# A change to a kernel

A Trainium2 kernel in raw Bass for eight cores. Each change is traced through the code before it is run; then its result is given, and at the end why.

## The inputs

From the reference program:

~~~python
kernel_name = 'mk_sandwich_d1_jaxref_1024_f8de48'
def setup_inputs(seed: int = 0):
    np.random.seed(seed)
    _w = jnp.asarray
    def _L0_attn_setup():
        import math
        import jax, jax.numpy as jnp
        import numpy as np
        NUM_HEAD = 16
        BLOCK_SIZE = 2048
        def get_slopes(n):
            def pow2(n):
                start = 2 ** (-2 ** (-(math.log2(n) - 3)))
                return [start * start ** i for i in range(n)]
            if math.log2(n).is_integer():
                return pow2(n)
            c = 2 ** math.floor(math.log2(n))
            return pow2(c) + get_slopes(2 * c)[0::2][:n - c]
        key = jax.random.key(seed)
        ks = jax.random.split(key, 5)
        B, T, C = (4, 2048, 1024)
        x = jax.random.normal(ks[0], (B, T, C), dtype=jnp.float32)
        Wq = 0.02 * jax.random.normal(ks[1], (C, C), dtype=jnp.float32)
        Wk = 0.02 * jax.random.normal(ks[2], (C, C), dtype=jnp.float32)
        Wv = 0.02 * jax.random.normal(ks[3], (C, C), dtype=jnp.float32)
        Wo = 0.02 * jax.random.normal(ks[4], (C, C), dtype=jnp.float32)
        return {'x': x, 'Wq': Wq, 'Wk': Wk, 'Wv': Wv, 'Wo': Wo}
    _L0_attn_in = _L0_attn_setup()
    def _L0_ffn_setup():
        import jax, jax.numpy as jnp
        import numpy as np
        E = 8
        TOP_K = 2
        LN_EPS = 1e-05
        def _layernorm(x, g, b):
            mu = jnp.mean(x, axis=-1, keepdims=True)
            var = jnp.var(x, axis=-1, keepdims=True)
            return (x - mu) * jax.lax.rsqrt(var + LN_EPS) * g + b
        key = jax.random.key(seed)
        ks = jax.random.split(key, 4)
        B, T, H, HF = (4, 2048, 1024, 2048)
        s_in = 1.0 / np.sqrt(H)
        s_hid = 1.0 / np.sqrt(HF)
        return {'x': jax.random.normal(ks[0], (B, T, H), dtype=jnp.float32), 'ln_g': jnp.ones((H,), dtype=jnp.float32), 'ln_b': jnp.zeros((H,), dtype=jnp.float32), 'rW': jax.random.normal(ks[1], (H, E), dtype=jnp.float32) * s_in, 'rb': jnp.zeros((E,), dtype=jnp.float32), 'W1': jax.random.normal(ks[2], (E, H, HF), dtype=jnp.float32) * s_in, 'b1': jnp.zeros((E, HF), dtype=jnp.float32), 'W2': jax.random.normal(ks[3], (E, HF, H), dtype=jnp.float32) * s_hid, 'b2': jnp.zeros((E, H), dtype=jnp.float32)}
    _L0_ffn_in = _L0_ffn_setup()
    _d = {
        "L0_attn_x": _L0_attn_in["x"],
        "L0_attn_Wq": _L0_attn_in["Wq"],
        "L0_attn_Wk": _L0_attn_in["Wk"],
        "L0_attn_Wv": _L0_attn_in["Wv"],
        "L0_attn_Wo": _L0_attn_in["Wo"],
        "L0_ffn_ln_g": _L0_ffn_in["ln_g"],
        "L0_ffn_ln_b": _L0_ffn_in["ln_b"],
        "L0_ffn_rW": _L0_ffn_in["rW"],
        "L0_ffn_rb": _L0_ffn_in["rb"],
        "L0_ffn_W1": _L0_ffn_in["W1"],
        "L0_ffn_b1": _L0_ffn_in["b1"],
        "L0_ffn_W2": _L0_ffn_in["W2"],
        "L0_ffn_b2": _L0_ffn_in["b2"],
    }
    _x0 = _d["L0_attn_x"]
    _d["L0_attn_x"] = jax.random.normal(jax.random.fold_in(jax.random.key(seed), 1), (8, 2048, 1024), dtype=_x0.dtype)
    del _x0
    return _d
~~~

## The kernel

This version passes the check below. Parts that the changes do not touch are left out, as marked.

~~~python
import math
import contextlib
import numpy as np
import concourse.bass as bass
import concourse.mybir as mybir
from concourse.bass_utils import run_bass_kernel_spmd
F32 = mybir.dt.float32
BF16 = mybir.dt.bfloat16
I32 = mybir.dt.int32
AF = mybir.ActivationFunctionType
ALU = mybir.AluOpType
AX = mybir.AxisListType.X
C = 1024
NH = 16
E = 8
HF = 2048
EPS = 1e-5
T = 2048
NC4 = 4
NPL = 23
BSZ = 256
TABR = 7 * 2048 + NPL * BSZ
SPARE = 256
KB = 1024
GRP = []
# ... lines 26 to 30 left out
NST = _f
NIT = NST + 2
NG = len(GRP)
STEP = [(g, kb) for g in range(NG) for kb in range(GRP[g][3])]
SUBW = [128, 256] + [512] * 6
PLN = 3
def _slopes(n):
    start = 2 ** (-(2 ** (-(math.log2(n) - 3))))
    return [start * start ** i for i in range(n)]
def _mask_counts():
    cnt, n = {}, 0
    for s, (g, kb) in enumerate(STEP):
        if kb >= 4 * GRP[g][0]:
            n += 1
            cnt[s] = n
    return cnt
class Plan:
    def __init__(self):
# ... lines 49 to 59 left out
        for g in range(NG):
# ... lines 61 to 73 left out
            for j, it in enumerate(its):
# ... lines 75 to 78 left out
                for (k, i, npart) in mine:
# ... lines 80 to 82 left out
                    if i == npart - 1:
                        self.end[it].append(self.num[k])
                        if k[0] == "O" and k[2] == 1:
                            o = k[1]
                            for nm, dl in (("sa", 1), ("r1", 3), ("x1", 4), ("sx", 5), ("r2", 7), ("u", 8), ("z", 9)):
                                self.pos[nm].setdefault(it + dl, []).append(o)
                            due.append([it + 11, ("Z", o)])
                        if k[0] == "X" and k[1] >= 5:
                            t = k[1]
                            for nm, dl in (("lns", -5), ("lnr", -3), ("lnz", -2)):
                                self.pos[nm].setdefault(max(it + dl, 0), []).append(t)
        assert not due, due
    def add(self, k):
        self.num[k] = len(self.unit)
        self.unit.append(k)
    def whole(self, it, k):
        self.add(k)
        npart = 4 if k[0] in "QKVO" else 1
        for i in range(npart):
            self.at[it].append((self.num[k], i, npart))
        self.end[it].append(self.num[k])
    def special(self, it, due):
        for d in sorted(due):
            if d[0] <= it:
                due.remove(d)
                kind, o = d[1]
                self.whole(it, d[1])
                if kind == "Z":
                    due.append([it + 3, ("R", o)])
                if kind == "R":
                    self.pos["e2"].setdefault(it + 2, []).append(o)
                    due.append([it + 3, ("P", o)])
                return
    def spread(self, c, p):
        o0 = 4 * (c - 1)
        t0 = 4 * (c + 1)
        if c == 0:
            return {0: [("V", t, 1) for t in range(4)] + [("X", 4)], 1: [("X", 5), ("V", 4, 0)],
                    2: [("X", 6), ("V", 4, 1)], 3: [("X", 7), ("V", 5, 0)], 4: [("V", 5, 1), ("V", 6, 0)],
                    5: [("V", 6, 1)], 6: [("V", 7, 0)], 7: [("V", 7, 1)]}[p]
        if c < 3:
            return {0: [("X", t0)],
                    1: [("X", t0 + 1), ("O", o0, 0), ("O", o0, 1)],
                    2: [("X", t0 + 2), ("V", t0, 0), ("V", t0, 1)],
# ... lines 127 to 131 left out
        if p in (1, 2, 4, 5):
            i = {1: 0, 2: 1, 4: 2, 5: 3}[p]
            return [("O", o0 + i, 0), ("O", o0 + i, 1)]
        return []
def build_core_program():
    nc = bass.Bass("TRN2", target_bir_lowering=False)
    def din(name, shape, dt):
        return nc.dram_tensor(name, shape, dt, kind="ExternalInput").ap()
    def dscr(name, shape, dt):
        return nc.dram_tensor(name, shape, dt, kind="Internal").ap()
# ... lines 142 to 156 left out
    y_out = nc.dram_tensor("y", [T, C], F32, kind="ExternalOutput").ap()
# ... lines 158 to 163 left out
    U = pl.unit
    N = pl.num
    MK = _mask_counts()
    slope = _slopes(NH)
    BLK = [p // 2 + (12 if p % 2 else 0) for p in range(NPL)]
    es = contextlib.ExitStack()
    with es:
        arena = es.enter_context(nc.sbuf_tensor("arena", [128, 208 * KB - 256], mybir.dt.uint8))
        base = nc.lookup_mloc(arena).addr
        def vt(name, shape, dt, off):
            return nc.alloc_sbuf_tensor_at(name, shape, dt, offset=base + off)
        WQ = vt("WQ", [128, 8192], BF16, 0)
        WK = vt("WK", [128, 8192], BF16, 16 * KB)
        WV = vt("WV", [128, 8192], BF16, 32 * KB)
        z1T = [vt("z1Ta", [128, 4096], BF16, 48 * KB), vt("z1Tb", [128, 4096], BF16, 56 * KB)]
        kT = vt("kT", [128, 16384], BF16, 64 * KB)
        VS = vt("VS", [128, 16384], BF16, 96 * KB)
        FS = vt("FS", [128, 1024], BF16, 128 * KB)
        WO = vt("WO", [128, 8192], BF16, 132 * KB)
# ... lines 183 to 193 left out
        CB = 204 * KB
# ... lines 195 to 213 left out
        tzT = [vt("tzT%d" % i, [128, 1024], BF16, (104 + 2 * i) * KB) for i in range(4)]
        tst = vt("tst", [128, 128], F32, 112 * KB)
        trs = vt("trs", [128, 512], F32, 113 * KB)
        tpos = vt("tpos", [128, 8], I32, 115 * KB)
        tdat = vt("tdat", [128, 16], F32, 115 * KB + 64)
        xsc = vt("xsc", [128, 1024], F32, 116 * KB)
        W1s = [vt("W1a", [128, 16384], BF16, 0), vt("W1b", [128, 16384], BF16, 64 * KB)]
        W2s = [vt("W2a", [128, 16384], BF16, 32 * KB), vt("W2b", [128, 16384], BF16, 96 * KB)]
        yb = [vt("yb%d" % i, [128, 2048], F32, (132 + 8 * i) * KB) for i in range(2)]
        hT = vt("hT", [128, 4096], BF16, 148 * KB)
        b2s = [vt("b2a", [128, 1024], F32, 156 * KB), vt("b2b", [128, 1024], F32, 160 * KB)]
        zg = [vt("zg%d" % i, [128, 2048], BF16, (164 + 4 * i) * KB) for i in range(3)]
        zT = [vt("zTa", [128, 2048], BF16, 176 * KB), vt("zTb", [128, 2048], BF16, 180 * KB)]
        b1s = [vt("b1s%d" % i, [128, 16], F32, 186 * KB + 64 * i) for i in range(3)]
        lst = [vt("lst%d" % i, [128, 4], F32, 187 * KB + 32 * i) for i in range(6)]
        toki = [vt("toki%d" % i, [128, 2], I32, 188 * KB + 32 * i) for i in range(6)]
        idx = vt("idx", [128, 7 * NPL], I32, 189 * KB)
        fst = vt("fst", [128, 16 * 20], F32, 190 * KB)
        x1f = vt("x1f", [128, 16384], F32, 64 * KB)
        accf = vt("accf", [128, 16384], F32, 0)
        ident = bfc[:, 0:128]
        ones = bfc[:, 128:256]
        cmask = bfc[:, 256:384]
        rev = cst[:, 0:8]
        kcst = cst[:, 8:16]
        bidx = cst[:, 16:16 + NPL]
        pcol = cst[:, 40:41]
        gcol = cst[:, 41:49]
        bcol = cst[:, 49:57]
        rbrow = cst[:, 57:65]
        tokf = cst[:, 65:81]
        PB = [es.enter_context(nc.psum_tensor("pb%d" % i, [128, 512], F32)) for i in range(8)]
        def pbf(i):
            return PB[i][:, :].bitcast(BF16)
        def ap(t, off, dims):
            a = t if isinstance(t, bass.AP) else t[:, :]
            return bass.AP(tensor=a.tensor, offset=a.offset + off, ap=[a.ap[0]] + dims)
        def sem(name):
            return es.enter_context(nc.semaphore(name))
        s_c, s_c2, s_small = sem("s_c"), sem("s_c2"), sem("s_small")
        s_init = sem("s_init")
        s_xh = [sem("s_xh%d" % i) for i in range(4)]
        s_x, s_st, s_rq, s_z1 = sem("s_x"), sem("s_st"), sem("s_rq"), sem("s_z1")
        s_wq, s_wk = [sem("s_wq%d" % i) for i in range(8)], [sem("s_wk%d" % i) for i in range(8)]
        s_wv, s_wo = [sem("s_wv0"), sem("s_wv1")], sem("s_wo")
        s_fu = sem("s_fu")
        s_f = [sem("s_f0"), sem("s_f1")]
        s_sc, s_ex, s_mk, s_pv = sem("s_sc"), sem("s_ex"), sem("s_mk"), sem("s_pv")
        s_dn, s_nm, s_rc, s_at = sem("s_dn"), sem("s_nm"), sem("s_rc"), sem("s_at")
        s_sa, s_r1, s_x1, s_sx, s_r2, s_u, s_z = (sem("s_sa"), sem("s_r1"), sem("s_x1"), sem("s_sx"), sem("s_r2"),
                                                  sem("s_u"), sem("s_z"))
        s_x0, s_x1s, s_us, s_zs = sem("s_x0"), sem("s_x1s"), sem("s_us"), sem("s_zs")
        s_m, s_d, s_e2, s_ps = sem("s_m"), sem("s_d"), sem("s_e2"), sem("s_ps")
        s_tab, s_ttab = [sem("s_tab0"), sem("s_tab1")], sem("s_ttab")
        s_dd = sem("s_dd")
        s_tx0 = [sem("s_tx0%d" % i) for i in range(4)]
        s_to, s_tsa, s_ta, s_tx, s_tsx, s_tr2, s_tu, s_tz_ = (sem("s_to"), sem("s_tsa"), sem("s_ta"), sem("s_tx"),
                                                             sem("s_tsx"), sem("s_tr2"), sem("s_tu"), sem("s_tz"))
        s_tzt, s_tze, s_trt, s_tlg, s_tm, s_td, s_te2, s_tp, s_tps = (
            sem("s_tzt"), sem("s_tze"), sem("s_trt"), sem("s_tlg"), sem("s_tm"), sem("s_td"), sem("s_te2"),
            sem("s_tp"), sem("s_tps"))
        s_idx = sem("s_idx")
        s_wf = [[sem("s_wf%d_%d" % (h, q)) for q in range(8)] for h in range(2)]
        s_ls = [sem("s_ls%d" % i) for i in range(6)]
        s_li = sem("s_li")
        s_zg = [sem("s_zg%d" % i) for i in range(3)]
        s_b1 = [sem("s_b1%d" % i) for i in range(3)]
        s_b2 = [sem("s_b20"), sem("s_b21")]
        s_t, s_te, s_h, s_ge, s_m2, s_ye, s_y, s_ad = (sem("s_t"), sem("s_te"), sem("s_h"), sem("s_ge"), sem("s_m2"),
                                                       sem("s_ye"), sem("s_y"), sem("s_ad"))
        s_x1l = [sem("s_x1l%d" % i) for i in range(4)]
        s_al = [sem("s_al%d" % i) for i in range(8)]
        s_fs, s_fr, s_fo, s_yo = sem("s_fs"), sem("s_fr"), sem("s_fo"), sem("s_yo")
        def evacuated(e, n):
            e.wait_ge(s_f[n % 2], n // 2 + 1)
        def off0(s):
            g, kb = STEP[s]
            return max(0, kb - 4 * GRP[g][0]) * 128
        block = es.enter_context(nc.Block())
        @block.sync
        def _(e):
            e.dma_start(out=xh[0][:, :], in_=x_in[0:128, :]).then_inc(s_xh[0], 16)
            e.dma_start(out=cst[:, :], in_=cst_in).then_inc(s_c, 16)
            e.dma_start(out=bfc[:, :], in_=bfc_in).then_inc(s_c, 16)
            for t in range(1, 4):
                e.dma_start(out=xh[t][:, :], in_=x_in[t * 128:(t + 1) * 128, :]).then_inc(s_xh[t], 16)
            e.dma_start(out=FS[:, :], in_=f_in).then_inc(s_c2, 16)
            e.dma_start(out=rwf[:, :], in_=rw_in).then_inc(s_c2, 16)
            e.dma_start(out=xr[:, :], in_=x_in[512:640, :]).then_inc(s_x, 16)
            e.dma_start(out=tab, in_=tab0_in).then_inc(s_dd, 16)
            e.dma_start(out=zd[T:T + SPARE, :], in_=z0_in).then_inc(s_dd, 16)
            e.dma_start(out=accd[T:T + SPARE, :], in_=x_in[0:SPARE, :]).then_inc(s_dd, 16)
            for it in range(NIT + 6):
                for t in pl.pos["lns"].get(it + 4, []) if it else \
                        [t for k in range(5) for t in pl.pos["lns"].get(k, [])]:
                    e.wait_ge(s_z1, t)
                    e.dma_start(out=xr[:, :], in_=x_in[t * 128:(t + 1) * 128, :]).then_inc(s_x, 16)
                for o in pl.pos["sa"].get(it, []):
                    if o >= 2:
                        e.wait_ge(s_x1s, 16 * (o - 1))
                        e.wait_ge(s_u, o - 1)
                    e.dma_start(out=xt_[o % 2][:, :], in_=x_in[o * 128:(o + 1) * 128, :]).then_inc(s_x0, 16)
                for o in pl.pos["x1"].get(it - 1, []):
                    e.wait_ge(s_x1, o + 1)
                    e.dma_start(out=x1d[o * 128:(o + 1) * 128, :], in_=xt_[o % 2][:, :]).then_inc(s_x1s, 16)
                    e.wait_ge(s_x1s, 16 * (o + 1))
                for o in pl.pos["z"].get(it - 1, []):
                    e.wait_ge(s_u, o + 1)
                    e.dma_start(out=accd[o * 128:(o + 1) * 128, :], in_=at_[o % 2][:, :]).then_inc(s_us, 16)
                    e.wait_ge(s_z, o + 1)
                    e.dma_start(out=zd[o * 128:(o + 1) * 128, :], in_=zt[:, :]).then_inc(s_zs, 16)
                    e.wait_ge(s_us, 16 * (o + 1))
                    e.wait_ge(s_zs, 16 * (o + 1))
            e.wait_ge(s_sc, 2 * NST)
            for i in range(4):
                e.dma_start(out=tx[i][:, :], in_=x_in[(12 + i) * 128:(13 + i) * 128, :]).then_inc(s_tx0[i], 16)
            for i in range(4):
                o = 12 + i
                e.wait_ge(s_tx, i + 1)
                e.dma_start(out=x1d[o * 128:(o + 1) * 128, :], in_=tx[i][:, :]).then_inc(s_x1s, 16)
                e.wait_ge(s_tz_, i + 1)
                e.dma_start(out=zd[o * 128:(o + 1) * 128, :], in_=tz[i][:, :]).then_inc(s_zs, 16)
                e.wait_ge(s_tu, i + 1)
                e.dma_start(out=accd[o * 128:(o + 1) * 128, :], in_=ta[i][:, :]).then_inc(s_us, 16)
            e.wait_ge(s_x1s, 16 * 16)
            e.wait_ge(s_m2, 16 * 22)
            for k in range(4):
                e.dma_start(out=x1f[:, k * 4096:(k + 1) * 4096].rearrange("p (t c) -> p t c", t=4),
                            in_=x1d[k * 512:(k + 1) * 512, :].rearrange("(t p) c -> p t c", p=128)
                            ).then_inc(s_x1l[k], 16)
            e.wait_ge(s_m2, 16 * 23)
            e.wait_ge(s_ad, 32 * NPL)
            for k in range(8):
                e.dma_start(out=accf[:, k * 2048:(k + 1) * 2048].rearrange("p (t c) -> p t c", t=2),
                            in_=accd[k * 256:(k + 1) * 256, :].rearrange("(t p) c -> p t c", p=128)
                            ).then_inc(s_al[k], 16)
            for t in range(16):
                e.wait_ge(s_fo, t + 1)
                e.dma_start(out=y_out[t * 128:(t + 1) * 128, :], in_=accf[:, t * 1024:(t + 1) * 1024]
                            ).then_inc(s_yo, 16)
            e.wait_ge(s_yo, 16 * 16)
        @block.gpsimd
        def _(e):
            def wqk(dc):
                e.dma_start(out=WQ[:, dc * 1024:(dc + 1) * 1024], in_=wq_in[:, dc, :]).then_inc(s_wq[dc], 16)
                e.dma_start(out=WK[:, dc * 1024:(dc + 1) * 1024], in_=wk_in[:, dc, :]).then_inc(s_wk[dc], 16)
            last_w = e.to_reg(E * 512 - 1)
            last_b2 = e.to_reg(E - 1)
            wqk(0)
            for half in range(2):
                e.dma_start(out=WV[:, :].rearrange("p (cc d) -> p cc d", cc=8)[:, :, half * 512:(half + 1) * 512],
# ... lines 365 to 386 left out
            for q in range(4):
                e.dma_start(out=W1s[0][:, q * 4096:(q + 1) * 4096], in_=w1_in[q * 128:(q + 1) * 128, :]
                            ).then_inc(s_wf[0][q], 16)
            for q in range(4):
# ... lines 391 to 398 left out
            def list_gather(p):
                e.indirect_dma_start(out=lst[p % 6][:, :], out_offset=None, in_=tab4,
                                     in_offset=bass.IndirectOffsetOnAxis(idx[:, p:p + 1], 0)).then_inc(s_ls[p % 6], 16)
            def z_gather(p):
                e.wait_ge(s_li, p + 1)
                if p >= 3:
                    e.wait_ge(s_t, 2 * (p - 2))
                for i in range(2):
                    e.indirect_dma_start(out=zg[p % 3][:, i * 1024:(i + 1) * 1024], out_offset=None, in_=zd,
                                         in_offset=bass.IndirectOffsetOnAxis(toki[p % 6][:, i:i + 1], 0)).then_inc(s_zg[p % 3], 16)
            def b1_gather(p):
                if p >= 3:
                    e.wait_ge(s_ge, 16 * (p - 2))
                e.indirect_dma_start(out=b1s[p % 3][:, :], out_offset=None, in_=b1_in,
                                     in_offset=bass.IndirectOffsetOnAxis(idx[:, 6 * NPL + p:6 * NPL + p + 1], 0)).then_inc(s_b1[p % 3], 16)
            def b2_gather(p):
                if p >= 2:
                    e.wait_ge(s_y, p - 1)
                e.indirect_dma_start(out=b2s[p % 2][:, :], out_offset=None, in_=b2_in,
                                     in_offset=bass.IndirectOffsetOnAxis(idx[:, 5 * NPL + p:5 * NPL + p + 1], 0),
                                     bounds_check=last_b2, oob_is_err=False).then_inc(s_b2[p % 2], 16)
            def w_gather(p, q):
# ... lines 421 to 427 left out
                col = (1 + q % 4) * NPL + p
                dst = W1s[h] if q < 4 else W2s[h]
                e.indirect_dma_start(out=dst[:, (q % 4) * 4096:(q % 4 + 1) * 4096], out_offset=None, in_=src,
                                     in_offset=bass.IndirectOffsetOnAxis(idx[:, col:col + 1], 0),
                                     bounds_check=last_w, oob_is_err=False).then_inc(s_wf[h][q], 16)
            def y_scatter(p):
                e.wait_ge(s_y, p + 1)
                if p >= 1:
                    e.wait_ge(s_ad, 32 * p)
                for i in range(2):
                    e.indirect_dma_start(out=accd, out_offset=bass.IndirectOffsetOnAxis(toki[p % 6][:, i:i + 1], 0),
                                         in_=yb[p % 2][:, i * 1024:(i + 1) * 1024], in_offset=None,
                                         compute_op=ALU.add).then_inc(s_ad, 16)
# ... lines 441 to 474 left out
        def _(e):
            def unit_part(n, i, npart):
# ... lines 477 to 488 left out
                elif kind in "QK":
                    c, dc = k[1], k[2]
                    W = WQ if kind == "Q" else WK
# ... lines 492 to 495 left out
                    for cc in range(lo, hi):
                        r = e.matmul(PB[bk][:, :], W[:, dc * 1024 + cc * 128:dc * 1024 + cc * 128 + 128],
                                     z1T[c % 2][:, cc * 512:(cc + 1) * 512], start=(cc == 0), stop=(cc == 7))
                elif kind == "V":
                    t, half = k[1], k[2]
                    c, j = t // 4, t % 4
# ... lines 502 to 504 left out
                    for cc in range(lo, hi):
                        r = e.matmul(PB[bk][:, :], z1T[c % 2][:, cc * 512 + j * 128:cc * 512 + j * 128 + 128],
                                     WV[:, cc * 1024 + half * 512:cc * 1024 + half * 512 + 512],
                                     start=(cc == 0), stop=(cc == 7))
                elif kind == "O":
                    o, half = k[1], k[2]
                    c, j = o // 4, o % 4
# ... lines 512 to 514 left out
                    for cc in range(lo, hi):
                        r = e.matmul(PB[bk][:, :], aT[c % 2][:, cc * 512 + j * 128:cc * 512 + j * 128 + 128],
                                     WO[:, cc * 1024 + half * 512:cc * 1024 + half * 512 + 512],
                                     start=(cc == 0), stop=(cc == 7))
                elif kind == "Z":
                    o = k[1]
                    e.wait_ge(s_z, o + 1)
                    for cc in range(8):
                        r = e.transpose(pbf(bk)[:, cc * 128:(cc + 1) * 128], zt[:, cc * 128:(cc + 1) * 128], ident)
                elif kind == "R":
                    o = k[1]
                    evacuated(e, N[("Z", o)])
                    for cc in range(8):
                        r = e.matmul(PB[bk][:, 0:8], zTr[:, cc * 128:(cc + 1) * 128], rwg[:, cc * 8:cc * 8 + 8],
                                     start=(cc == 0), stop=(cc == 7))
                elif kind == "P":
                    o = k[1]
                    e.wait_ge(s_m, o + 1)
                    e.matmul(PB[bk][:, 0:8], cmask, mcur[:, 0:8], start=True, stop=False)
                    r = e.matmul(PB[bk][:, 0:8], ones, mrun[:, :], start=False, stop=True)
                elif kind == "C":
                    e.wait_ge(s_init, 1)
                    for cc in range(8):
# ... lines 538 to 555 left out
            def weighted(s):
                g, kb = STEP[s]
                c, p, f, kn = GRP[g]
                q0 = off0(s)
                if kb == 0 and g >= 1:
                    e.wait_ge(s_dn, g)
                    e.wait_ge(s_nm, g)
                if g == 0:
                    evacuated(e, N[("V", kb, 0)])
                if kb == 0 and c == 0 and p == 4:
                    for t in range(4):
                        evacuated(e, N[("V", t, 1)])
                if kb == 0 and c >= 1 and p == 0:
                    for t in range(4 * c, 4 * c + 4):
                        evacuated(e, N[("V", t, 0)])
# ... lines 571 to 589 left out
            for it in range(NIT):
                if it < NST:
                    scores(it)
                for (n, i, npart) in pl.at[it]:
                    unit_part(n, i, npart)
                if it >= 2:
                    weighted(it - 2)
            nfu = len(U)
            tbk = [(0, 1), (2, 3), (6, 7), (4, 5)]
            def out_part(i, lo, hi):
                for cc in range(lo, hi):
                    for half in range(2):
                        r = e.matmul(PB[tbk[i][half]][:, :], aT[1][:, cc * 512 + i * 128:cc * 512 + i * 128 + 128],
                                     WO[:, cc * 1024 + half * 512:cc * 1024 + half * 512 + 512],
                                     start=(cc == 0), stop=(cc == 7))
                return r
            e.wait_ge(s_ex, 2 * NST)
            e.wait_ge(s_at, 31)
            out_part(0, 0, 7)
            out_part(1, 0, 7)
            e.wait_ge(s_at, 32)
            out_part(0, 7, 8).then_inc(s_to, 1)
            out_part(1, 7, 8).then_inc(s_to, 1)
            evacuated(e, nfu - 2)
            evacuated(e, nfu - 1)
            out_part(2, 0, 8).then_inc(s_to, 1)
            e.wait_ge(s_dn, 32)
            e.wait_ge(s_nm, 32)
            out_part(3, 0, 8).then_inc(s_to, 1)
            for i in range(4):
                e.wait_ge(s_tz_, i + 1)
                e.wait_ge(s_ta, i + 1)
                for cc in range(8):
                    r = e.transpose(pbf(tbk[i][0])[:, cc * 128:(cc + 1) * 128], tz[i][:, cc * 128:(cc + 1) * 128], ident)
                r.then_inc(s_tzt, 1)
                if i >= 1:
                    e.wait_ge(s_tze, i)
                    for cc in range(8):
                        r = e.matmul(PB[1][:, (i - 1) * 8:i * 8], tzT[i - 1][:, cc * 128:(cc + 1) * 128],
                                     rwg[:, cc * 8:cc * 8 + 8], start=(cc == 0), stop=(cc == 7))
                    r.then_inc(s_trt, 1)
            e.wait_ge(s_tze, 4)
            for cc in range(8):
                r = e.matmul(PB[1][:, 24:32], tzT[3][:, cc * 128:(cc + 1) * 128],
                             rwg[:, cc * 8:cc * 8 + 8], start=(cc == 0), stop=(cc == 7))
            r.then_inc(s_trt, 1)
            e.wait_ge(s_tm, 1)
            for j in range(4):
                e.matmul(PB[3][:, 32:40], ones, mcur[:, j * 8:j * 8 + 8], start=(j == 0), stop=False)
            e.matmul(PB[3][:, 32:40], ones, mrun[:, :], start=False, stop=True).then_inc(s_tp, 1)
            for i in range(4):
                e.matmul(PB[3][:, i * 8:i * 8 + 8], ones, mrun[:, :], start=True, stop=False)
                for j in range(i):
                    e.matmul(PB[3][:, i * 8:i * 8 + 8], ones, mcur[:, j * 8:j * 8 + 8], start=False, stop=False)
                r = e.matmul(PB[3][:, i * 8:i * 8 + 8], cmask, mcur[:, i * 8:i * 8 + 8], start=False, stop=True)
            r.then_inc(s_tp, 1)
            def turn(p):
                e.wait_ge(s_zg[p % 3], 32 * (p // 3 + 1))
                for k in range(2):
                    if p >= 1:
                        e.wait_ge(s_te, 2 * (p - 1) + k + 1)
                    for j in range(4):
                        for i in range(2):
                            cc = 4 * k + j
                            r = e.transpose(pbf(6 + k)[:, j * 256 + i * 128:j * 256 + i * 128 + 128],
                                            zg[p % 3][:, i * 1024 + cc * 128:i * 1024 + cc * 128 + 128], ident)
                    r.then_inc(s_t, 1)
            e.wait_ge(s_tps, 1)
            turn(0)
            for p in range(NPL):
                h = p % 2
                e.wait_ge(s_te, 2 * (p + 1))
                for fc in range(16):
                    if fc % 4 == 0:
                        e.wait_ge(s_wf[h][fc // 4], 16 * (p // 2 + 1))
                    if 16 * p + fc >= 2:
                        e.wait_ge(s_ge, 16 * p + fc - 1)
                    for cc in range(8):
                        w0 = (fc // 4) * 4096 + cc * 512 + (fc % 4) * 128
                        r = e.matmul(PB[4 + fc % 2][:, 0:256], W1s[h][:, w0:w0 + 128],
                                     zT[h][:, cc * 256:(cc + 1) * 256], start=(cc == 0), stop=(cc == 7))
                    r.then_inc(s_h, 1)
                if p + 1 < NPL:
                    turn(p + 1)
                if p >= 1:
                    e.wait_ge(s_ye, 4 * p)
                for fc in range(16):
                    e.wait_ge(s_ge, 16 * p + fc + 1)
                    if fc % 4 == 0:
                        e.wait_ge(s_wf[h][4 + fc // 4], 16 * (p // 2 + 1))
                    for i in range(2):
                        for hs in range(2):
                            r = e.matmul(PB[2 * i + hs][:, :], hT[:, fc * 256 + i * 128:fc * 256 + i * 128 + 128],
                                         W2s[h][:, fc * 1024 + hs * 512:fc * 1024 + hs * 512 + 512],
                                         start=(fc == 0), stop=(fc == 15))
                    r.then_inc(s_m2, 1)
        @block.scalar
        def _(e):
            def rs(st, v, o):
                e.activation(st[:, o:o + 1], st[:, v:v + 1], AF.Ln, bias=epsv[:, 0:1], scale=1.0)
                e.drain()
                return e.activation(st[:, o + 1:o + 2], st[:, o:o + 1], AF.Exp, bias=0.0, scale=-0.5)
            def rs2(st, v, o):
                e.activation(st[:, o:o + 1], st[:, v:v + 1], AF.Ln, bias=epsv[:, 0:1], scale=1.0)
                e.drain()
                e.activation(st[:, o + 1:o + 2], st[:, o:o + 1], AF.Exp, bias=0.0, scale=-0.5)
                e.activation(st[:, o + 2:o + 3], st[:, o:o + 1], AF.Exp, bias=0.0, scale=-1.0)
                e.drain()
                e.activation(st[:, o + 3:o + 4], st[:, o + 2:o + 3], AF.Ln, bias=epsv[:, 1:2], scale=-EPS)
                e.drain()
                return e.activation(st[:, o + 4:o + 5], st[:, o + 3:o + 4], AF.Exp, bias=0.0, scale=-0.5)
            def ln_r(t):
                sp = st1[:, (t % 2) * 16:(t % 2) * 16 + 16]
                e.wait_ge(s_st, t + 1)
                rs(sp, 13, 14).then_inc(s_rq, 1)
            e.wait_ge(s_init, 1)
            for t in range(5):
                ln_r(t)
            for it in range(NIT + 20):
                if it < NST:
                    g, kb = STEP[it]
                    c, p, f, kn = GRP[g]
                    q0 = off0(it)
                    w = SUBW[p]
                    for hp in range(2):
                        h = 2 * p + hp
                        e.wait_ge(s_sc, 2 * it + hp + 1)
                        if it >= 4:
                            e.wait_ge(s_pv, it - 3)
                        for sb in range(q0 // w, 512 // w):
                            a0, a1 = max(q0, sb * w), (sb + 1) * w
                            bias = slope[h] * (128.0 * kb + 64.0 - (512.0 * c + sb * w + w / 2))
                            r = e.activation(slab[it % 4][:, hp * 512 + a0:hp * 512 + a1],
                                             PB[2 * (it % 2) + hp][:, a0:a1], AF.Exp, bias=float(bias), scale=0.125)
                        r.then_inc(s_ex, 1)
                for g in range(NG):
                    c, p, f, kn = GRP[g]
                    if f + kn + 1 == it:
                        e.wait_ge(s_pv, f + kn)
                        if g >= 1:
                            e.wait_ge(s_at, g)
                        fn = AF.Copy if p < PLN else AF.Ln
                        e.activation(den[:, :], PB[5][:, :], fn).then_inc(s_dn, 1)
                        if p >= PLN:
                            e.drain()
                            e.activation(den[:, :], den[:, :], AF.Exp, bias=0.0, scale=-1.0).then_inc(s_rc, 1)
                for n in pl.end[it] if it < NIT else []:
                    if U[n][0] == "O":
                        o, half = U[n][1], U[n][2]
                        e.wait_ge(s_fu, n + 1)
                        if o >= 2 and half == 0:
                            e.wait_ge(s_us, 16 * (o - 1))
                            e.wait_ge(s_z, o - 1)
                        e.copy(at_[o % 2][:, half * 512:(half + 1) * 512], PB[6 + n % 2][:, :]
                               ).then_inc(s_f[n % 2], 1)
                for t in pl.pos["lnr"].get(it, []):
                    ln_r(t)
                for o in pl.pos["r1"].get(it, []):
                    e.wait_ge(s_sa, o + 1)
                    rs(stO[:, (o % 2) * 32:(o % 2) * 32 + 32], 13, 14).then_inc(s_r1, 1)
                for o in pl.pos["r2"].get(it, []):
                    e.wait_ge(s_sx, o + 1)
                    rs2(stO[:, (o % 2) * 32:(o % 2) * 32 + 32], 17, 18).then_inc(s_r2, 1)
                for o in pl.pos["e2"].get(it, []):
                    e.wait_ge(s_d, o + 1)
                    e.activation(rsc[:, 61:62], rsc[:, 60:61], AF.Exp, bias=0.0, scale=1.0).then_inc(s_e2, 1)
            tbk = [(0, 1), (2, 3), (6, 7), (4, 5)]
            def norm_in(i):
                st = tst[:, i * 32:i * 32 + 32]
                e.wait_ge(s_tsa, i + 1)
                rs(st, 13, 14)
                e.activation(st[:, 24:25], st[:, 12:13], AF.Copy, bias=0.0, scale=-1.0)
                e.drain()
                e.activation(st[:, 25:26], st[:, 24:25], AF.Copy, bias=0.0, scale=st[:, 15:16])
                e.drain()
                for half in range(2):
                    r = e.activation(ta[i][:, half * 512:(half + 1) * 512], PB[tbk[i][half]][:, :], AF.Identity,
                                     bias=st[:, 25:26], scale=st[:, 15:16])
                r.then_inc(s_ta, 1)
            def second(i):
                st = tst[:, i * 32:i * 32 + 32]
                e.wait_ge(s_tsx, i + 1)
                rs2(st, 17, 18).then_inc(s_tr2, 1)
            def evac_z(i):
                e.wait_ge(s_tzt, i + 1)
                e.copy(tzT[i][:, :], pbf(tbk[i][0])).then_inc(s_tze, 1)
            for j in range(7):
                if 0 <= j - 2 < 4:
                    evac_z(j - 2) if j - 2 < 0 else None
                if j < 4:
                    norm_in(j)
                if 0 <= j - 1 < 4:
                    second(j - 1)
                if 0 <= j - 2 < 4:
                    evac_z(j - 2)
            e.wait_ge(s_td, 1)
            e.activation(trs[:, 244:248], trs[:, 240:244], AF.Exp, bias=0.0, scale=1.0).then_inc(s_te2, 1)
            for p in range(NPL):
                e.wait_ge(s_b1[p % 3], 16 * (p // 3 + 1))
                if p >= 1:
                    e.wait_ge(s_m2, 16 * p)
                for fc in range(16):
                    e.wait_ge(s_h, 16 * p + fc + 1)
                    e.activation(hT[:, fc * 256:(fc + 1) * 256], PB[4 + fc % 2][:, 0:256], AF.Gelu,
                                 bias=b1s[p % 3][:, fc:fc + 1], scale=1.0).then_inc(s_ge, 1)
            for t in range(16):
                st = fst[:, t * 20:t * 20 + 20]
                e.wait_ge(s_fs, t + 1)
                rs(st, 13, 14)
                e.activation(st[:, 16:17], st[:, 12:13], AF.Copy, bias=0.0, scale=-1.0)
                e.drain()
                e.activation(st[:, 17:18], st[:, 16:17], AF.Copy, bias=0.0, scale=st[:, 15:16])
                e.drain()
                e.activation(accf[:, t * 1024:(t + 1) * 1024], accf[:, t * 1024:(t + 1) * 1024], AF.Identity,
                             bias=st[:, 17:18], scale=st[:, 15:16]).then_inc(s_fr, 1)
        @block.vector
        def _(e):
            def stats(st, so, do, b0, b1):
                e.bn_stats(st[:, so:so + 6], b0)
                e.bn_stats(st[:, so + 6:so + 12], b1)
                e.drain()
                return e.bn_aggr(st[:, do:do + 2], st[:, so:so + 12])
            def halves(b):
                return b[:, 0:512], b[:, 512:1024]
            def ln_s(t):
                sp = st1[:, (t % 2) * 16:(t % 2) * 16 + 16]
                xb = xh[t] if t < 4 else xr
                if t < 4:
                    e.wait_ge(s_xh[t], 16)
                else:
                    e.wait_ge(s_x, 16 * (t - 3))
                if t >= 2:
                    e.wait_ge(s_z1, t - 1)
                stats(sp, 0, 12, *halves(xb)).then_inc(s_st, 1)
            def ln_z(t):
                sp = st1[:, (t % 2) * 16:(t % 2) * 16 + 16]
                xb = xh[t] if t < 4 else xr
                zb = z1h[t] if t < 5 else z1s
                e.wait_ge(s_rq, t + 1)
                if t >= 6:
                    e.wait_ge(s_fu, N[("X", t - 1)] + 1)
                e.tensor_scalar(zb[:, :], xb[:, :], sp[:, 12:13], sp[:, 15:16], ALU.subtract, ALU.mult
                                ).then_inc(s_z1, 1)
            def top2(q, nt, logits, bc_rb, rel):
                def b3(off):
                    return ap(q, off, [[8, nt], [1, 8]])
                def col(off):
                    return ap(q, off, [[1, nt]])
                def spread(off):
                    return ap(q, off, [[1, nt], [0, 8]])
                rv = ap(rev, 0, [[0, nt], [1, 8]])
                s = 48 * nt
                e.tensor_tensor(b3(0), logits, bc_rb, ALU.add).then_inc(rel, 1)
                e.drain()
                e.reduce_max(col(s), b3(0), axis=AX)
                e.drain()
                e.tensor_tensor(b3(8 * nt), b3(0), spread(s), ALU.is_equal)
                e.drain()
                e.tensor_tensor(b3(8 * nt), b3(8 * nt), rv, ALU.mult)
                e.drain()
                e.reduce_max(col(s + 2 * nt), b3(8 * nt), axis=AX)
                e.drain()
                e.tensor_tensor(b3(16 * nt), rv, spread(s + 2 * nt), ALU.is_equal)
                e.drain()
                e.scalar_tensor_tensor(b3(0), b3(16 * nt), -1e30, b3(0), ALU.mult, ALU.add)
                e.drain()
                e.reduce_max(col(s + nt), b3(0), axis=AX)
                e.drain()
                e.tensor_tensor(b3(8 * nt), b3(0), spread(s + nt), ALU.is_equal)
                e.drain()
                e.tensor_tensor(b3(8 * nt), b3(8 * nt), rv, ALU.mult)
                e.drain()
                e.reduce_max(col(s + 3 * nt), b3(8 * nt), axis=AX)
                e.drain()
                e.tensor_tensor(b3(24 * nt), rv, spread(s + 3 * nt), ALU.is_equal)
                e.drain()
            def picks(q, nt, tok, dt_):
                s = 48 * nt
                e.tensor_scalar(ap(q, s + 14 * nt, [[1, nt]]), ap(q, s + 13 * nt, [[1, nt]]), 1.0, None, ALU.add)
                e.drain()
                e.reciprocal(ap(q, s + 15 * nt, [[1, nt]]), ap(q, s + 14 * nt, [[1, nt]]))
                e.drain()
                e.tensor_copy(ap(dt_, 1, [[4, nt]]), ap(q, s + 15 * nt, [[1, nt]]))
                e.tensor_tensor(ap(dt_, 3, [[4, nt]]), ap(q, s + 15 * nt, [[1, nt]]), ap(q, s + 13 * nt, [[1, nt]]),
                                ALU.mult)
                e.tensor_copy(ap(dt_, 0, [[4, nt], [2, 2]]), ap(tok, 0, [[1, nt], [0, 2]]))
            def rows(q, nt, ranks, rel, pos):
                s = 48 * nt
                for k in range(2):
                    r = e.tensor_tensor(ap(q, (32 + 8 * k) * nt, [[8, nt], [1, 8]]), ranks,
                                        ap(q, (16 + 8 * k) * nt, [[8, nt], [1, 8]]), ALU.mult)
                if rel is not None:
                    r.then_inc(rel, 1)
                e.drain()
                e.reduce_sum(ap(q, s + 6 * nt, [[1, 2 * nt]]), ap(q, 32 * nt, [[8, 2 * nt], [1, 8]]), axis=AX)
                e.drain()
                return e.tensor_tensor(pos, ap(q, s + 6 * nt, [[1, 2 * nt]]), ap(q, s + 8 * nt, [[1, 2 * nt]]), ALU.add)
            def evac(n):
                k = U[n]
# ... lines 889 to 891 left out
                if kind == "X":
                    t = k[1]
                    c, j = t // 4, t % 4
                    e.tensor_copy(ap(z1T[c % 2], j * 128, [[512, 8], [1, 128]]),
                                  pbf(bk).rearrange("p (cc t) -> p cc t", cc=8)).then_inc(s_f[n % 2], 1)
                elif kind == "Q":
                    c, dc = k[1], k[2]
                    e.tensor_copy(qT[(8 * c + dc) % 2][:, :], PB[bk][:, :]).then_inc(s_f[n % 2], 1)
                elif kind == "K":
                    c, dc = k[1], k[2]
                    e.tensor_copy(kT[:, dc * 2048 + c * 512:dc * 2048 + c * 512 + 512], PB[bk][:, :]
                                  ).then_inc(s_f[n % 2], 1)
                elif kind == "V":
                    t, half = k[1], k[2]
                    if n < pl.nhead:
                        e.wait_ge(s_c2, 32)
                    e.tensor_tensor(VS[:, t * 1024 + half * 512:t * 1024 + half * 512 + 512],
                                    PB[bk][:, :], FS[:, half * 512:half * 512 + 512], ALU.mult
                                    ).then_inc(s_f[n % 2], 1)
                elif kind == "C":
                    e.tensor_tensor(rbc[:, :], PB[bk][:, 0:8], rbrow, ALU.add).then_inc(s_f[n % 2], 1)
                elif kind == "Z":
                    e.tensor_copy(zTr[:, :], pbf(bk)).then_inc(s_f[n % 2], 1)
                elif kind == "R":
                    o = k[1]
                    top2(rsc, 1, ap(PB[bk], 0, [[8, 1], [1, 8]]), ap(rbc, 0, [[8, 1], [1, 8]]), s_f[n % 2])
                    e.tensor_tensor(rsc[:, 60:61], rsc[:, 49:50], rsc[:, 48:49], ALU.subtract).then_inc(s_d, 1)
                    e.tensor_scalar(rsc[:, 56:58], rsc[:, 50:52], -2048.0, 16383.0, ALU.mult, ALU.add)
                    e.tensor_tensor(mcur[:, 0:8], rsc[:, 16:24], rsc[:, 24:32], ALU.add).then_inc(s_m, 1)
                elif kind == "P":
                    o = k[1]
                    e.wait_ge(s_e2, o + 1)
# ... lines 924 to 950 left out
            for it in range(NIT + 20):
# ... lines 952 to 998 left out
                for g in range(NG):
                    c, p, f, kn = GRP[g]
                    if f + kn + 2 == it:
                        if p == 0 and c >= 2:
                            e.wait_ge(s_fu, N[("O", 4 * (c - 2) + 3, 1)] + 1)
                        if p < PLN:
# ... lines 1005 to 1013 left out
            def t_stats(i):
                e.wait_ge(s_to, i + 1)
                stats(tst[:, i * 32:i * 32 + 32], 0, 12, PB[tbk[i][0]][:, :], PB[tbk[i][1]][:, :]).then_inc(s_tsa, 1)
            def t_x1(i):
                st = tst[:, i * 32:i * 32 + 32]
                e.wait_ge(s_ta, i + 1)
                e.wait_ge(s_tx0[i], 16)
                e.tensor_tensor(tx[i][:, :], ta[i][:, :], tx[i][:, :], ALU.add).then_inc(s_tx, 1)
                e.drain()
                stats(st, 0, 16, *halves(tx[i])).then_inc(s_tsx, 1)
            def t_z(i):
                st = tst[:, i * 32:i * 32 + 32]
                e.wait_ge(s_tr2, i + 1)
                e.tensor_scalar(ta[i][:, :], tx[i][:, :], st[:, 16:17], st[:, 19:20], ALU.subtract, ALU.mult
                                ).then_inc(s_tu, 1)
                e.drain()
                e.tensor_scalar(tz[i][:, :], ta[i][:, :], st[:, 22:23], None, ALU.mult).then_inc(s_tz_, 1)
# ... lines 1031 to 1095 left out
            def tokens(p):
                e.wait_ge(s_ls[p % 6], 16 * (p // 6 + 1))
                if p >= 6:
                    e.wait_ge(s_ad, 32 * (p - 5))
                e.tensor_copy(toki[p % 6][:, :], ap(lst[p % 6], 0, [[2, 2]])).then_inc(s_li, 1)
            def turned(p):
                for k in range(2):
                    e.wait_ge(s_t, 2 * p + k + 1)
                    for j in range(4):
                        cc = 4 * k + j
                        r = e.tensor_scalar(zT[p % 2][:, cc * 256:(cc + 1) * 256], pbf(6 + k)[:, j * 256:(j + 1) * 256],
                                            gcol[:, cc:cc + 1], bcol[:, cc:cc + 1], ALU.mult, ALU.add)
                    r.then_inc(s_te, 1)
# ... lines 1109 to 1111 left out
            for p in range(NPL):
# ... lines 1113 to 1118 left out
                for i in range(2):
                    for hs in range(2):
                        y0 = i * 1024 + hs * 512
                        e.tensor_tensor(yb[p % 2][:, y0:y0 + 512], PB[2 * i + hs][:, :],
                                        b2s[p % 2][:, hs * 512:(hs + 1) * 512], ALU.add).then_inc(s_ye, 1)
                e.drain()
                for i in range(2):
# ... lines 1126 to 1130 left out
            for t in range(16):
# ... lines 1132 to 1135 left out
                for t2 in ([t - 1] if 1 <= t < 15 else [14, 15] if t == 15 else []):
# ... lines 1137 to 1139 left out
                    e.tensor_tensor(accf[:, t2 * 1024:(t2 + 1) * 1024], accf[:, t2 * 1024:(t2 + 1) * 1024],
                                    x1f[:, t2 * 1024:(t2 + 1) * 1024], ALU.add).then_inc(s_fo, 1)
    return nc
def _host_consts():
    import ml_dtypes
    BF = ml_dtypes.bfloat16
# ... lines 1146 to 1160 left out
    tab0[:, 0] = T + np.arange(TABR) % SPARE
    return fac, bfc.astype(BF), cst, tab0, np.zeros((SPARE, C), BF)
def kernel(L0_attn_x, L0_attn_Wq, L0_attn_Wk, L0_attn_Wv, L0_attn_Wo,
           L0_ffn_ln_g, L0_ffn_ln_b, L0_ffn_rW, L0_ffn_rb, L0_ffn_W1,
           L0_ffn_b1, L0_ffn_W2, L0_ffn_b2):
    x = np.ascontiguousarray(np.asarray(L0_attn_x, dtype=np.float32))
    def f32(a):
        return np.asarray(a, np.float32)
    def by_col(w):
        return np.ascontiguousarray(f32(w).reshape(8, 128, 8, 128).transpose(1, 2, 0, 3).reshape(128, 8, 1024))
    def by_row(w):
        return np.ascontiguousarray(f32(w).reshape(8, 128, 1024).transpose(1, 0, 2))
    fac, bfc, cst, tab0, z0 = _host_consts()
    cst[:, 41:49] = f32(L0_ffn_ln_g).reshape(8, 128).T
# ... lines 1175 to 1189 left out
    res = run_bass_kernel_spmd(nc, in_maps, core_ids=list(range(8)))
    return np.stack([np.asarray(res.results[c]["y"]) for c in range(8)], axis=0)
~~~

## The check

Each version is built for the chip and then run in the instruction-level simulator with its race detector on. The run must end, and the outputs must be finite and agree with the reference within bounds. A version can fail by a data race, a semaphore race, a deadlock, NaN or inf, wrong values, a read of memory that it has not written, or a refusal by the build. The simulator fills memory that was never written with NaN and refuses most reads of bytes that still belong to an earlier tile.

## Change 1, to the kernel above

~~~diff
--- before.py
+++ after.py
@@ -286,6 +286,7 @@
         s_fs, s_fr, s_fo, s_yo = sem("s_fs"), sem("s_fr"), sem("s_fo"), sem("s_yo")
         def evacuated(e, n):
             e.wait_ge(s_f[n % 2], n // 2 + 1)
+        HB = [4, 5, 4, 5, 0, 1, 2, 3, 4, 5, 0, 1, 2, 3, 4, 5]
         def off0(s):
             g, kb = STEP[s]
             return max(0, kb - 4 * GRP[g][0]) * 128
@@ -662,17 +663,22 @@
                 for fc in range(16):
                     if fc % 4 == 0:
                         e.wait_ge(s_wf[h][fc // 4], 16 * (p // 2 + 1))
-                    if 16 * p + fc >= 2:
+                    if fc in (2, 3):
                         e.wait_ge(s_ge, 16 * p + fc - 1)
+                    elif fc >= 8:
+                        e.wait_ge(s_ge, 16 * p + fc - 5)
+                    elif p >= 1 and fc < 2:
+                        e.wait_ge(s_ge, 16 * p - 1 + fc)
+                    elif p >= 1:
+                        e.wait_ge(s_ye, 4 * (p - 1) + fc - 3)
                     for cc in range(8):
                         w0 = (fc // 4) * 4096 + cc * 512 + (fc % 4) * 128
-                        r = e.matmul(PB[4 + fc % 2][:, 0:256], W1s[h][:, w0:w0 + 128],
+                        r = e.matmul(PB[HB[fc]][:, 0:256], W1s[h][:, w0:w0 + 128],
                                      zT[h][:, cc * 256:(cc + 1) * 256], start=(cc == 0), stop=(cc == 7))
                     r.then_inc(s_h, 1)
                 if p + 1 < NPL:
                     turn(p + 1)
-                if p >= 1:
-                    e.wait_ge(s_ye, 4 * p)
+                e.wait_ge(s_ge, 16 * p + 14)
                 for fc in range(16):
                     e.wait_ge(s_ge, 16 * p + fc + 1)
                     if fc % 4 == 0:
@@ -790,7 +796,7 @@
                     e.wait_ge(s_m2, 16 * p)
                 for fc in range(16):
                     e.wait_ge(s_h, 16 * p + fc + 1)
-                    e.activation(hT[:, fc * 256:(fc + 1) * 256], PB[4 + fc % 2][:, 0:256], AF.Gelu,
+                    e.activation(hT[:, fc * 256:(fc + 1) * 256], PB[HB[fc]][:, 0:256], AF.Gelu,
                                  bias=b1s[p % 3][:, fc:fc + 1], scale=1.0).then_inc(s_ge, 1)
             for t in range(16):
                 st = fst[:, t * 20:t * 20 + 20]
~~~

### Trace

1. The hunks in order.
 - `HB = [4, 5, 4, 5, 0, 1, 2, 3, 4, 5, 0, 1, 2, 3, 4, 5]` is added: a bank per `fc` for the first FFN product.
 - The tensor block's waits before each hidden product change. They were one `s_ge` distance of two; they are now four cases on `s_ge` or `s_ye`.
 - The output moves from `PB[4 + fc % 2]` to `PB[HB[fc]]`, columns 0:256.
 - `if p >= 1: e.wait_ge(s_ye, 4 * p)` before the second product is removed, and `e.wait_ge(s_ge, 16 * p + 14)` is added.
 - The scalar block's Gelu reads `PB[HB[fc]]`.

2. Do producer and consumer use the same bank? PE writes `PB[HB[fc]]` and increments `s_h` on the last of eight matmuls. The scalar engine waits `s_h >= 16p+fc+1` and reads `PB[HB[fc]][:, 0:256]`, then increments `s_ge` to 16p+fc+1. `HB` is defined in the enclosing function before `block`, so both closures see it. It has 16 entries for `fc` 0..15. The data pairing holds.

3. Bank reuse inside one `p`, by hand. Gelu of `fc` brings `s_ge` to 16p+fc+1.
 - fc=2 on bank 4 follows fc=0: 16p+1 is needed, and the wait is 16p+2-1 = 16p+1.
 - fc=3 on bank 5 follows fc=1: needed 16p+2, waited 16p+2.
 - fc=8 on bank 4 follows fc=2: needed 16p+3, waited 16p+8-5 = 16p+3.
 - fc=9 follows fc=3: 16p+4 both ways.
 - fc=10 on bank 0 follows fc=4: 16p+5 both. fc=11, 12, 13 follow 5, 6, 7: 16p+6, +7, +8 both.
 - fc=14 on bank 4 follows fc=8: 16p+9 both. fc=15 follows fc=9: 16p+10 both.
 Every reuse has exactly the count it needs.

4. Bank reuse across `p`. At p=1, fc=0 writes bank 4, last read by Gelu (0,14), which gives `s_ge`=15; the wait is 16-1+0 = 15. fc=1 waits 16, equal to Gelu (0,15). At p=22 the values are 351 and 352, and Gelu (21,14) gives 336+15 = 351. These match too.

5. Banks 0 to 3 after the previous second product. The vector engine reads `PB[2 * i + hs]` in the order 0, 1, 2, 3 and increments `s_ye` once each, so bank b of p-1 is free at 4(p-1)+b+1. PE waits `4 * (p - 1) + fc - 3`: at p=1, fc=4 (bank 0) waits 1, fc=5 (bank 1) waits 2, fc=6 waits 3, fc=7 waits 4. At p=22 the values are 85 to 88, against 4·21+1..4. The later pass over `yb` follows a drain; the printed `s_ye` readers are the only printed PSUM reads there. While PE writes bank 0, the vector engine may read bank 1 or later, which is a different bank and so no collision.

6. Is the removed `s_ye >= 4p` still provided before the second product? fc=7 waits 4(p-1)+4 = 4p on the same engine, earlier in program order. For p=0 the old code had no wait either and none is needed for a previous pass. The requirement is met by fc=7.

7. The second product writes banks 0..3 from its first `fc`. Those banks last held hidden products 10..13, whose Gelus end at 16p+14. The added wait is 16p+14. Gelus 14 and 15 may still read banks 4 and 5, which this product does not write. The per-`fc` wait `16 * p + fc + 1` still guards `hT`. A 256-column product leaves the other columns stale, but each second-product group begins with `start=(fc == 0)` over 512 columns; the Trainium skill's PSUM page says that the first flag clears the whole bank's bits and overwrites. One group per bank is open at a time, since a hidden group closes at cc=7 before the next use.

8. The p=0 case: fc=4..7 take no wait at all on banks 0..3. Who read these last?
 - Bank 0 and bank 2 held z transposes, copied by `evac_z`; PE waited `s_tze >= 4`.
 - Scalar reads in `norm_in` precede `s_ta`, on which PE waited up to 4, and the vector reads in `t_stats` precede `s_tsa`, which `norm_in` waits for.
 - Bank 1 held the logits and bank 3 the ranks and totals, read by the vector engine in lines partly left out. PE waits `s_tps >= 1`, then turns the gathered rows, then waits `s_te >= 2`.
 - `s_te` comes from `turned(0)` on the vector engine. Its data come through `idx`, the list gather and `toki`, so the totals in bank 3 must have been read before. The Trainium skill's PSUM page gives the vector queue as strict FIFO, and each tail step there precedes `turned(0)`.
 The unguarded first trip is thus covered by the `s_te` wait that stands before the `fc` loop.

9. Can the earlier `s_ye` wait close a cycle? At p, PE at fc=4 waits for the vector engine to add p-1. That needs `s_m2` = 16p, issued by PE before `h(p)`; `b2` of p-1; and whatever the vector iteration does before the add. If that iteration required `turned(p + 1)`, the program would hang, because `turn(p + 1)` stands after the hidden loop. Lines 1113 to 1118 are left out. With `turned(0)` consumed by PE before p=0, the matching place is `turned(p)` in iteration p-1, whose transposes were issued before the second product of p-1. That order gives no cycle.

10. The Pool queue could add one: a weight gather waiting on hidden progress of p ahead of something the adds of p-1 need, such as `y_scatter(p - 3)` or a list gather. `b1_gather(p)` needs `s_ge` 16(p-2), `z_gather(p)` needs `s_t` 2(p-2), `b2_gather(p)` needs `s_y` p-1: all lag by two or more items. The conditions in `w_gather` and the Pool loop are left out, so this remains a small open risk.

11. Scalar side: Gelu at p waits `s_m2 >= 16p`, issued by PE before the `fc` loop of p. PE at fc=2 waits for Gelu (p,0), which needs only `s_h` 16p+1, already issued. The wait 16p+14 needs `s_h` up to 16p+14, all 16 of which are issued. No loop arises.

12. Semaphores: `s_ge` is incremented only by the scalar engine and `s_ye` only by the vector engine, one at a time, so no threshold can be met by a different increment. SBUF placement and operand shapes are unchanged.

13. Weighing: all bank counts match exactly on first, middle and last trips. The riskiest new access is the p=0 write of `PB[3]` at fc=7, closed by `e.wait_ge(s_te, 2 * (p + 1))` behind `s_tps`. What remains is a hang through unprinted vector or Pool ordering, which the printed lines do not suggest. The forecast is a pass.

Verdict before the run: it passes the check (chance of passing: 87 in 100).

### Result

The version passed the check. It also gave the right result on a Trainium2 chip.

## Why change 1 passed

A near version failed with a data race:

~~~text
PsumBankConflict: PSUM bank conflict (core 0): Activation READ(pb4) and the earlier PE WRITE(pb4) both use PSUM bank 4, partitions 0-31, and nothing orders them: the earlier instruction is PE instruction #3419 and engine Activation is only synchronized with PE instructions through #3403.
Prior Instruction I-6849 :  PE Matmult out=[dt.float32@pb4_set+256:[[512, 128], [1, 256]]] in=[dt.bfloat16@zTa_126_set+1792:[[2048, 128], [1, 256]], dt.bfloat16@W1a_114_set+3840:[[16384, 128], [1, 128]]] start_tensor_calc=False stop_tensor_calc=True tile_size=(128, 128) tile_position=(0, 0)  update:S[s_h]++1
[cut]
~~~

From that version to this one:

~~~diff
--- before.py
+++ after.py
@@ -287,6 +287,5 @@
         def evacuated(e, n):
             e.wait_ge(s_f[n % 2], n // 2 + 1)
-        def hslot(fc):
-            return 256 * (fc // 2 % 2)
+        HB = [4, 5, 4, 5, 0, 1, 2, 3, 4, 5, 0, 1, 2, 3, 4, 5]
         def off0(s):
             g, kb = STEP[s]
@@ -665,15 +664,20 @@
                     if fc % 4 == 0:
                         e.wait_ge(s_wf[h][fc // 4], 16 * (p // 2 + 1))
-                    if 16 * p + fc >= 4:
-                        e.wait_ge(s_ge, 16 * p + fc - 3)
+                    if fc in (2, 3):
+                        e.wait_ge(s_ge, 16 * p + fc - 1)
+                    elif fc >= 8:
+                        e.wait_ge(s_ge, 16 * p + fc - 5)
+                    elif p >= 1 and fc < 2:
+                        e.wait_ge(s_ge, 16 * p - 1 + fc)
+                    elif p >= 1:
+                        e.wait_ge(s_ye, 4 * (p - 1) + fc - 3)
                     for cc in range(8):
                         w0 = (fc // 4) * 4096 + cc * 512 + (fc % 4) * 128
-                        r = e.matmul(PB[4 + fc % 2][:, hslot(fc):hslot(fc) + 256], W1s[h][:, w0:w0 + 128],
+                        r = e.matmul(PB[HB[fc]][:, 0:256], W1s[h][:, w0:w0 + 128],
                                      zT[h][:, cc * 256:(cc + 1) * 256], start=(cc == 0), stop=(cc == 7))
                     r.then_inc(s_h, 1)
                 if p + 1 < NPL:
                     turn(p + 1)
-                if p >= 1:
-                    e.wait_ge(s_ye, 4 * p)
+                e.wait_ge(s_ge, 16 * p + 14)
                 for fc in range(16):
                     e.wait_ge(s_ge, 16 * p + fc + 1)
@@ -793,5 +797,5 @@
                 for fc in range(16):
                     e.wait_ge(s_h, 16 * p + fc + 1)
-                    e.activation(hT[:, fc * 256:(fc + 1) * 256], PB[4 + fc % 2][:, hslot(fc):hslot(fc) + 256], AF.Gelu,
+                    e.activation(hT[:, fc * 256:(fc + 1) * 256], PB[HB[fc]][:, 0:256], AF.Gelu,
                                  bias=b1s[p % 3][:, fc:fc + 1], scale=1.0).then_inc(s_ge, 1)
             for t in range(16):
~~~

The easiest break is a PE write into a bank that another engine still reads. The wait before each hidden product prevents it with the exact count for p >= 1; at p=0, fc=0, 1 and 4 to 7 take no such wait and rest on the waits that stand before the `fc` loop.

On banks 4 and 5, fc=2 and fc=3 wait `s_ge` 16p+1 and 16p+2, fc=8 and 9 wait 16p+3 and 16p+4, fc=14 and 15 wait 16p+9 and 16p+10. Each is the Gelu of that bank's previous product. On banks 0 to 3, `e.wait_ge(s_ye, 4 * (p - 1) + fc - 3)` orders fc=4..7 after the vector adds for p >= 1, and `e.wait_ge(s_ge, 16 * p + 14)` orders the second product after Gelu 13. At fc=7 the `s_ye` wait equals 4p, so the removed wait is still provided.

The near version put two 256-column slots in one bank and waited only `16 * p + fc - 3`, and nothing at all on `s_ge` before fc=0 to 3 of p=0. Its message names the write at `pb4_set+256` with `W1a_114_set+3840`, which is cc=7 of fc=2. Activation was synchronized through #3403, 16 PE instructions before #3419, which fits the two groups of eight matmuls of fc=1 and fc=2, so the read is likely the Gelu of fc=0. The columns are disjoint but the bank is the same. The rule comes from the message, and the Trainium skill's PSUM page agrees: engines must be kept apart by bank and quadrant, not by address. `HB` with `16 * p + fc - 1` at fc=2 restores that order.

The trace in hindsight. Step 3 decided it, with steps 4, 5 and 7; their counts recompute correctly. Step 11 is false in "which needs only `s_h` 16p+1": Gelu (p,0) also waits `s_b1[p % 3]` at 16(p//3+1) and, for p >= 1, `s_m2` at 16p. Step 10 is false in "all lag by two or more items": `z_gather(p)` also waits `s_li >= p + 1`, the count that `tokens(p)` of the same item gives. Steps 8, 9 and 10 rested partly on left-out lines: the vector reads of banks 1 and 3 before `turned(0)`, the place of `turned(p)`, and the Pool order. The result settles the open doubt about a hang in steps 9 and 10, and the detector reported no unordered access on the first trip of step 8. The chip run gave the right result as well.

To carry over. When matmul outputs are spread over more PSUM banks or slots, find for each write the last reader of the whole bank, not of the same columns, and check that the wait reaches its exact count, including at the change of item and where another product shares the bank.
